# Rescheduling the ScalarE rounding of the shared-expert weight units over the first MoE steps of a gated two-stage MoE kernel

A Trainium2 kernel in raw Bass, reviewed for correctness before it was run.

## The reference

~~~python
import numpy as np
import jax
import jax.numpy as jnp
def _softmax(x, axis=-1):
    return jax.nn.softmax(x, axis=axis)
def _gelu(x):
    return jax.nn.gelu(x, approximate=True)
def _silu(x):
    return jax.nn.silu(x)
def _sigmoid(x):
    return jax.nn.sigmoid(x)
def _layernorm(x, axis=-1, eps=1e-05):
    m = jnp.mean(x, axis=axis, keepdims=True)
    v = jnp.var(x, axis=axis, keepdims=True)
    return (x - m) / jnp.sqrt(v + eps)
def _scatter_add(tgt, idx, src, axis=0):
    return tgt.at[idx].add(src)
def _segment_sum(src, seg, n):
    return jax.ops.segment_sum(src, seg, n)
kernel_name = 'mk_flamingo_gated_d1_seqx_r8_3665f5'
def setup_inputs(seed: int=0):
    np.random.seed(seed)
    _w = jnp.asarray
    def _rec_inputs():
        import jax
        import jax.numpy as jnp
        _rk = jax.random.key(seed)
        x = -0.000125 + 0.9999 * jax.random.normal(jax.random.fold_in(_rk, 1), (4, 256, 256), jnp.float32)
        _lenS = 256 - jax.random.randint(jax.random.fold_in(_rk, 7), (4,), 0, max(1, 256 // 4) + 1, jnp.int32)
        _lenS2 = 256 - jax.random.randint(jax.random.fold_in(_rk, 8), (4,), 0, max(1, 256 // 4) + 1, jnp.int32)
        itok_BxS_13_99985 = jax.random.randint(jax.random.fold_in(_rk, 11), (4, 256), 13, 99986, jnp.int32)
        _ctx_2048P = jax.random.normal(jax.random.fold_in(_rk, 12), (4, 16, 256), jnp.float32)
        _ctx_2048c = jax.random.dirichlet(jax.random.fold_in(_rk, 512), 0.3 * jnp.ones((16,), jnp.float32), (4, 256))
        _ctx_2048t = jnp.einsum('bsk,bkd->bsd', _ctx_2048c, _ctx_2048P)
        _ctx_2048t = _ctx_2048t * jax.lax.rsqrt(jnp.mean(jnp.square(_ctx_2048t)) + 1e-12) * 0.953939
        ctx_2048 = 6.82029e-06 + 0.0200006 * (_ctx_2048t + 0.3 * jax.random.normal(jax.random.fold_in(_rk, 612), (4, 256, 256), jnp.float32))
        _g = jax.random.normal(jax.random.fold_in(_rk, 9001), (2, 1), jnp.float32)
        _g = jnp.sign(_g) * jnp.maximum(jnp.abs(_g), 1.0) + (_g == 0) * 1.0
        g_xattn = _g[0]
        g_ffn = _g[1]
        return (x, itok_BxS_13_99985, ctx_2048, g_xattn, g_ffn)
    x, itok_BxS_13_99985, ctx_2048, g_xattn, g_ffn = _rec_inputs()
    def _L0_xattn_setup():
        import jax, jax.numpy as jnp
        import numpy as np
        B, S, D = (4, 512, 256)
        E = 4
        F = 1024 // E
        VOCAB = 12500
        key = jax.random.key(seed)
        k1, k2, k3, k4, k5 = jax.random.split(key, 5)
        hidden_states = jax.random.normal(k1, (B, S, D), dtype=jnp.float32)
        token_ids = jax.random.randint(k2, (B, S), 0, VOCAB, dtype=jnp.int64)
        Wg = jax.random.normal(k3, (E, F, D), dtype=jnp.float32) * 0.02
        Wu = jax.random.normal(k4, (E, F, D), dtype=jnp.float32) * 0.02
        Wd = jax.random.normal(k5, (E, D, F), dtype=jnp.float32) * 0.02
        return {'hidden_states': hidden_states, 'token_ids': token_ids, 'Wg': Wg, 'Wu': Wu, 'Wd': Wd}
    _L0_xattn_all = _L0_xattn_setup()
    _L0_xattn_in = {k: v for k, v in _L0_xattn_all.items() if k in ()}
    del _L0_xattn_all
    def _L0_ffn_setup():
        import jax, jax.numpy as jnp
        import numpy as np
        B, S, H = (4, 256, 256)
        E, I, IS = (16, 176, 704)
        TOP_K = 4
        NORM_TOPK_PROB = False
        def _routing_weights(x, router_w):
            logits = x @ router_w.T
            probs = jax.nn.softmax(logits.astype(jnp.float32), axis=-1)
            vals, idx = jax.lax.top_k(probs, TOP_K)
            if NORM_TOPK_PROB:
                vals = vals / jnp.sum(vals, axis=-1, keepdims=True)
            T = x.shape[0]
            w_dense = jnp.zeros((T, probs.shape[-1]), probs.dtype)
            w_dense = w_dense.at[jnp.arange(T)[:, None], idx].set(vals)
            return w_dense.astype(x.dtype)
        def _moe_experts(x, gate_w, up_w, down_w, w_dense):
            def body(acc, ew):
                gw, uw, dw, w = ew
                h = jax.nn.silu(x @ gw.T) * (x @ uw.T)
                return (acc + w[:, None] * (h @ dw.T), None)
            acc, _ = jax.lax.scan(body, jnp.zeros_like(x), (gate_w, up_w, down_w, w_dense.T))
            return acc
        key = jax.random.key(seed)
        ks = jax.random.split(key, 9)
        s = 0.02
        return {'hidden_states': jax.random.normal(ks[0], (B, S, H), jnp.float32), 'router_w': jax.random.normal(ks[1], (E, H), jnp.float32) * s, 'gate_w': jax.random.normal(ks[2], (E, I, H), jnp.float32) * s, 'up_w': jax.random.normal(ks[3], (E, I, H), jnp.float32) * s, 'down_w': jax.random.normal(ks[4], (E, H, I), jnp.float32) * s, 'shared_gate_w': jax.random.normal(ks[5], (IS, H), jnp.float32) * s, 'shared_up_w': jax.random.normal(ks[6], (IS, H), jnp.float32) * s, 'shared_down_w': jax.random.normal(ks[7], (H, IS), jnp.float32) * s, 'se_gate_w': jax.random.normal(ks[8], (1, H), jnp.float32) * s}
    _L0_ffn_all = _L0_ffn_setup()
    _L0_ffn_in = {k: v for k, v in _L0_ffn_all.items() if k in ('router_w', 'gate_w', 'up_w', 'down_w', 'shared_gate_w', 'shared_up_w', 'shared_down_w', 'se_gate_w')}
    del _L0_ffn_all
    return {'x': x, 'itok_BxS_13_99985': itok_BxS_13_99985, 'ctx_2048': ctx_2048, 'g_xattn': g_xattn, 'g_ffn': g_ffn, 'L0_ffn_router_w': _L0_ffn_in['router_w'], 'L0_ffn_gate_w': _L0_ffn_in['gate_w'], 'L0_ffn_up_w': _L0_ffn_in['up_w'], 'L0_ffn_down_w': _L0_ffn_in['down_w'], 'L0_ffn_shared_gate_w': _L0_ffn_in['shared_gate_w'], 'L0_ffn_shared_up_w': _L0_ffn_in['shared_up_w'], 'L0_ffn_shared_down_w': _L0_ffn_in['shared_down_w'], 'L0_ffn_se_gate_w': _L0_ffn_in['se_gate_w']}
def reference(x, itok_BxS_13_99985, ctx_2048, g_xattn, g_ffn, L0_ffn_router_w, L0_ffn_gate_w, L0_ffn_up_w, L0_ffn_down_w, L0_ffn_shared_gate_w, L0_ffn_shared_up_w, L0_ffn_shared_down_w, L0_ffn_se_gate_w):
    import jax
    import jax.numpy as jnp
    def _L0_xattn_ref(hidden_states, token_ids, Wg, Wu, Wd):
        import jax, jax.numpy as jnp
        import numpy as np
        B, S, D = (4, 512, 256)
        E = 4
        F = 1024 // E
        VOCAB = 12500
        tokens_per_expert = VOCAB // E
        tid = jnp.clip(token_ids, 0, VOCAB - 1)
        expert_ids = jnp.minimum(tid // tokens_per_expert, E - 1)
        out = jnp.zeros_like(hidden_states)
        for e in range(E):
            g = jax.nn.silu(jnp.einsum('bsd,fd->bsf', hidden_states, Wg[e]))
            u = jnp.einsum('bsd,fd->bsf', hidden_states, Wu[e])
            y = jnp.einsum('bsf,df->bsd', g * u, Wd[e])
            out = jnp.where((expert_ids == e)[..., None], y, out)
        return out
    def _L0_ffn_ref(hidden_states, router_w, gate_w, up_w, down_w, shared_gate_w, shared_up_w, shared_down_w, se_gate_w):
        import jax, jax.numpy as jnp
        import numpy as np
        B, S, H = (4, 256, 256)
        E, I, IS = (16, 176, 704)
        TOP_K = 4
        NORM_TOPK_PROB = False
        def _routing_weights(x, router_w):
            logits = x @ router_w.T
            probs = jax.nn.softmax(logits.astype(jnp.float32), axis=-1)
            vals, idx = jax.lax.top_k(probs, TOP_K)
            if NORM_TOPK_PROB:
                vals = vals / jnp.sum(vals, axis=-1, keepdims=True)
            T = x.shape[0]
            w_dense = jnp.zeros((T, probs.shape[-1]), probs.dtype)
            w_dense = w_dense.at[jnp.arange(T)[:, None], idx].set(vals)
            return w_dense.astype(x.dtype)
        def _moe_experts(x, gate_w, up_w, down_w, w_dense):
            def body(acc, ew):
                gw, uw, dw, w = ew
                h = jax.nn.silu(x @ gw.T) * (x @ uw.T)
                return (acc + w[:, None] * (h @ dw.T), None)
            acc, _ = jax.lax.scan(body, jnp.zeros_like(x), (gate_w, up_w, down_w, w_dense.T))
            return acc
        b, s, h = hidden_states.shape
        x = hidden_states.reshape(-1, h)
        w_dense = _routing_weights(x, router_w)
        moe_out = _moe_experts(x, gate_w, up_w, down_w, w_dense)
        shared = jax.nn.silu(x @ shared_gate_w.T) * (x @ shared_up_w.T) @ shared_down_w.T
        shared = jax.nn.sigmoid(x @ se_gate_w.T) * shared
        return (moe_out + shared).reshape(b, s, h)
    x = x + jnp.tanh(g_xattn[0]) * _L0_xattn_ref(_layernorm(x, axis=-1), itok_BxS_13_99985, ctx_2048, ctx_2048, ctx_2048)
    x = x + jnp.tanh(g_ffn[0]) * _L0_ffn_ref(_layernorm(x, axis=-1), L0_ffn_router_w, L0_ffn_gate_w, L0_ffn_up_w, L0_ffn_down_w, L0_ffn_shared_gate_w, L0_ffn_shared_up_w, L0_ffn_shared_down_w, L0_ffn_se_gate_w)
    return x
_drawn_inputs = setup_inputs
def setup_inputs(seed=0):
    import zlib
    import numpy as np
    out = dict(_drawn_inputs(seed))
    spreads = {}
    factors = {'L0_ffn_router_w': 8.0,
     'L0_ffn_gate_w': 8.0,
     'L0_ffn_up_w': 8.0,
     'L0_ffn_down_w': 8.0,
     'L0_ffn_shared_gate_w': 4.228,
     'L0_ffn_shared_up_w': 4.207,
     'L0_ffn_shared_down_w': 4.196,
     'L0_ffn_se_gate_w': 8.0}
    for name, (base, spread) in spreads.items():
        noise = np.random.default_rng([zlib.crc32(name.encode()), seed]).standard_normal(out[name].shape)
        drawn = base * np.exp(spread * noise) if base else spread * noise
        out[name] = jnp.asarray(drawn.astype(out[name].dtype))
    for name, factor in factors.items():
        out[name] = (out[name] * factor).astype(out[name].dtype)
    return out
~~~

## The kernel before

This version passed the check below.

Parts that the change does not touch are left out, as marked.

~~~python
from contextlib import ExitStack
import concourse.bass as bass
from concourse import mybir
P = 128
D = 256
KD = D // P
NT = 8
TOK = NT * P
E1, E2, TOPK = 4, 16, 4
I2 = 176
IB = I2 - P
LO = 64
CH = 4
CA = CH - 1
T1 = NT + E1 - 1
T2 = (TOPK * TOK + E2 * (P - 1)) // P
J1, J2 = T1 + 1, T2 + 1
BEFORE = NT // 2
N2 = T1 + CA * NT + BEFORE
N3 = N2 + T2
N = N3 + NT - BEFORE
GB = T1 + NT
YB = T1 + NT + BEFORE
LATE = E2 - TOPK + 1
G = 4
EARLY = G + NT
RING = 8
S1 = 6
WARM = 20
VOCAB = 12500
EPS = 1e-5
NZ = E2 + 2
GU, DA, DB1, DB2 = 0, 4 * 2 * I2, 4 * 2 * I2 + 2 * D, 4 * 2 * I2 + 3 * D
SLOT = 4 * 2 * I2 + 4 * D
RAW = 2 * 2 * I2 + 2 * D
SB = 2
SHARED_SLOT = [12, 13, 14, 16]
ALU = mybir.AluOpType
ACT = mybir.ActivationFunctionType
AX = mybir.AxisListType
F32 = mybir.dt.float32
F32R = mybir.dt.float32r
I32 = mybir.dt.int32
C_TRI, C_ONE, C_IOTA, C_ROW1, C_ROW2 = 0, P, 2 * P, 3 * P, 3 * P + NT
C_BEFORE = C_ROW2 + TOPK * NT
C_THR = C_BEFORE + E2 * E2
C_START = C_THR + S1
C_END = C_START + J2
R_RANK, R_TOT, R_INV = 160, 288, 432
def f32(ap):
    return ap.bitcast(F32)
def moe_kernel(nc, x, tok, gates, ctx_w, units, router, const_a, const_b, out):
    xn_d = nc.dram_tensor("xn_d", (TOK, D), F32).ap()
    y_d = nc.dram_tensor("y_d", ((TOPK * NT + T2) * P, D), F32).ap()
    with ExitStack() as ctx:
        used = [0]
        total = nc.sbuf_bytes_remaining // 64 * 64 - 64
        first = -(-nc.sbuf_base // 32) * 32
        ctx.enter_context(nc.sbuf_tensor("arena", [P, total // 4], F32))
        def at(name, shape, offset, dt=F32):
            return nc.alloc_sbuf_tensor_at(name, shape, dt, offset=first + offset)
        def sb(name, shape, dt=F32):
            size = 4
            for s in shape[1:]:
                size *= s
            here, used[0] = used[0], used[0] + -(-size // 32) * 32
            assert used[0] <= total, (name, used[0], total)
            return at(name, shape, here, dt)
        W = sb("W", [P, E2 + 1, SLOT], F32R)
        stage = sb("stage", [P, SB, RAW])
        xT = sb("xT", [P, NT, 2, KD * P], F32R)
        xs = sb("xs", [P, NT, D])
        xg = sb("xg", [P, G, D])
        act = sb("act", [P, 2, D])
        hid = sb("hid", [P, 2, D])
        hT = sb("hT", [P, 2, 5, P], F32R)
        ysb = sb("ysb", [P, 4, D])
        ca = sb("ca", [P, P + 1 + J2])
        rraw = sb("rraw", [P, KD, NZ])
        rw = sb("rw", [P, 2, KD * NZ], F32R)
        tsb = sb("tsb", [P, NT], I32)
        gsb = sb("gsb", [P, 2])
        tg = sb("tg", [P, 2])
        stats = sb("stats", [P, NT, 6])
        mv = sb("mv", [P, 2, NT, 2])
        half = sb("half", [P, 1])
        rstd = sb("rstd", [P, 2, NT])
        shift = sb("shift", [P, 2, NT])
        mask = sb("mask", [P, J1])
        wk = sb("wk", [P, TOPK, NT])
        wse = sb("wse", [P, NT])
        gidx = sb("gidx", [P, NT], I32)
        gidx2 = sb("gidx2", [P, J2], I32)
        didx = sb("didx", [P, J2], I32)
        tile1 = sb("tile1", [P, 2, J1], I32)
        etile = sb("etile", [P, J2], I32)
        ident = ca[:, 0:P]
        lane = ca[:, P:P + 1]
        cw = at("cw", [P, E1, 2, KD * D], 8 * SLOT * 4, F32R)
        off = [10 * SLOT * 4]
        def tmp(name, shape, dt=F32):
            size = 4
            for s in shape[1:]:
                size *= s
            here, off[0] = off[0], off[0] + -(-size // 32) * 32
            assert off[0] <= 12 * SLOT * 4
            return at(name, shape, here, dt)
        cb = tmp("cb", [P, C_END])
        cr = tmp("cr", [P, 2, P], F32R)
        oh = tmp("oh", [P, TOPK, NT * E2])
        best = tmp("best", [P, NT, 8])
        which = tmp("which", [P, NT, 8], mybir.dt.uint32)
        lg = tmp("lg", [P, NT, E2 + TOPK + 1])
        pr = tmp("pr", [P, NT, E2 + TOPK + 1])
        eq2 = tmp("eq2", [P, NT * E2])
        eq = tmp("eq", [P, NT * E2])
        sel = tmp("sel", [P, NT * E2], F32R)
        key = tmp("key", [P, NT * E2])
        cum = tmp("cum", [P, E2 * E2])
        mx = tmp("mx", [P, NT])
        lt = tmp("lt", [P, NT, S1], F32R)
        starts = tmp("starts", [P, S1])
        sm = tmp("sm", [P, 4, J1])
        sm3 = tmp("sm3", [P, J1, E1 - 1])
        cnt = tmp("cnt", [P, 2, E2])
        cnti = tmp("cnti", [P, 2, E2], I32)
        posi = tmp("posi", [P, TOPK * NT], I32)
        posj = tmp("posj", [P, TOPK * NT], I32)
        start = tmp("start", [P, TOPK * NT])
        started = tmp("started", [E2, J2], F32R)
        bm = tmp("bm", [P, 2, NT // 2, P], F32R)
        am = tmp("am", [P, 2, NT // 2, J2], F32R)
        inv = tmp("inv", [P, 2, J2])
        xn = at("xn", [P, NT, D], 15 * SLOT * 4)
        fin = at("fin", [P, NT, TOPK, D], 0)
        diag = at("diag", [P, 2, TOPK, P], 4 * SLOT * 4)
        def bank(name):
            return ctx.enter_context(nc.psum_tensor(name, [P, 512], F32))
        psR = bank("psR")
        psX = bank("psX")
        psG = [bank(f"psG{i}") for i in range(2)]
        psH = [bank(f"psH{i}") for i in range(2)]
        psYb = [bank(f"psY{i}") for i in range(2)]
        def psY(y):
            return psYb[y % 2][:, 0:D]
        def sem(name):
            return ctx.enter_context(nc.semaphore(name))
        s_tok, s_cb, s_gate, s_ca, s_rw = (sem(n) for n in ("tok_in", "const_b_in", "gates_in", "const_a_in", "router_in"))
        s_stage = [sem(f"stage_in{i}") for i in range(SB)]
        s_x = [sem(f"token_tile_in{i}") for i in range(NT)]
        s_cr = sem("routing_consts_rounded")
        s_rwhi, s_rwlo = sem("router_hi"), sem("router_lo")
        s_whi, s_wlo, s_wlo_pool = sem("unit_hi"), sem("unit_lo"), sem("unit_lo_by_pool")
        s_tanh = sem("tanh_done")
        s_v = sem("vector_chain")
        s_sel, s_rank = sem("selection_ready"), sem("ranks_done")
        s_ab, s_inv = sem("one_hots_ready"), sem("inverse_step_done")
        s_idx, s_pairs = sem("token_order_ready"), sem("first_moe_steps_ready")
        s_half, s_var, s_rstd = sem("exponent_set"), sem("variance_ready"), sem("rstd_ready")
        s_shift, s_shift2 = sem("shift_ready"), sem("second_shift_ready")
        s_xs = [sem(f"residual_started{i}") for i in range(NT)]
        s_xn1, s_xn = sem("first_normed"), sem("second_normed")
        s_xnd = sem("normed_stored")
        s_zero = sem("packed_gap_zeroed")
        s_started, s_count = sem("experts_started"), sem("started_experts_counted")
        s_idx2, s_et = sem("sorted_rows_known"), sem("tile_experts_ready")
        s_early = [sem(f"early_rows_in{i}") for i in range(EARLY)]
        s_gath = [sem(f"sorted_rows_in{i}") for i in range(RING)]
        s_scat = [sem(f"y_scattered{i}") for i in range(4)]
        s_fin = [sem(f"results_in{i}") for i in range(NT)]
        s_out = sem("out_stored")
        s_xt, s_xhi, s_xlo = sem("x_transposed"), sem("xT_hi"), sem("xT_lo")
        s_mm1, s_act, s_hid = sem("inner_done"), sem("silu_done"), sem("hidden_ready")
        s_ht, s_hthi, s_htlo = sem("hidden_transposed"), sem("hT_hi"), sem("hT_lo")
        s_mm2 = sem("outer_done")
        s_yacc = sem("outer_added")
        s_ysb = sem("y_copied")
        s_lgt, s_sub, s_exp = sem("logits_done"), sem("logits_shifted"), sem("exp_done")
        s_diag, s_sum = sem("diagonals_ready"), sem("results_summed")
        s_comb = sem("combined")
        block = ctx.enter_context(nc.Block())
        NU = 2 + CH + E2
        def second(n):
            return N2 <= n < N3
        def shared_step(n):
            s = n - T1 if n < N2 else n - T1 - T2
            return (s % CA, s // CA) if s < CA * NT else (CA, s - CA * NT)
        def y_group(n):
            if n < T1:
                return n
            if second(n):
                return YB + n - N2
            c, t = shared_step(n)
            return T1 + t if c < CA else T1 + NT + t + (T2 if n >= N3 else 0)
        def y_edges(n):
            if n < T1 or second(n):
                return True, True
            c, _ = shared_step(n)
            return c in (0, CA), c >= CA - 1
        def x_group(n):
            if n < T1:
                return n
            return GB + n - N2 if second(n) else T1 + shared_step(n)[1]
        def x_slot(g):
            if g < T1:
                return NT - 3 + g % 3
            return g - T1 if g < GB else (g - GB) % 2
        def x_at(n):
            if n == 0:
                return [1, 2]
            if n < GB - 2:
                return [n + 2]
            return [GB + n + 2 - N2] if second(n + 2) else []
        def last_use(g):
            before = [n for n in range(N3) if x_group(n) < g and x_slot(x_group(n)) == x_slot(g)]
            return max(before) if before else None
        def wait_y_read(eng, y):
            if YB <= y < YB + T2:
                eng.wait_ge(s_ysb, y - YB + 1)
            else:
                eng.wait_ge(s_yacc, y + 1 - (T2 if y > YB else 0))
        def rows_of(j):
            if j < EARLY:
                return xn[:, j - G, :] if j >= G else xg[:, j, :]
            i = (j - EARLY) % RING
            return xg[:, i, :] if i < G else f32(xT[:, 2 + (i - G) // 2, (i - G) % 2, :])
        def rows_sem(j):
            return (s_early[j], 16) if j < EARLY else (s_gath[(j - EARLY) % RING], 16 * ((j - EARLY) // RING + 1))
        RANKS_AT, INVERSE_AT = 10, 15
        SPLIT_AT = {-1: [0, 1, 2], 1: [3], 4: [4], 7: [5], 10: [6], T1: [7], T1 + 2: [8], T1 + 4: [9], T1 + 6: [10],
                    T1 + 8: [11], T1 + 11: [12], T1 + 14: [13], T1 + 17: [14], T1 + 20: [15], T1 + 23: [16],
                    T1 + 24: [17], T1 + 26: [18]}
        POOL_LO = [0, 2, 3, 4, 5, 6, 7, 8, 9, 10, 11, 12, 13, 14, 15]
        HI_AT = {n - 2 + m: (u, m) for n, u in ((4, 4), (7, 5), (10, 6)) for m in range(3)}
        LATE_AT = {N2 + 6 * i + m + (1 if i < 2 else 2): (2 + CH + LATE + i, m) for i in range(TOPK - 1) for m in range(3)}
        HI_AT.update(LATE_AT)
        LO_AT = {n + 3: part for n, part in LATE_AT.items()}
        def wait_unit(eng, u):
            if u in POOL_LO:
                eng.wait_ge(s_wlo_pool, POOL_LO.index(u) + 1)
            else:
                eng.wait_ge(s_wlo, u - sum(p < u for p in POOL_LO) + 1)
        def unit_slot(u):
            return SHARED_SLOT[u - 2] if u < 2 + CH else u - 2 - CH
        BY_PE = range(1, NT, 2)
        def mid(ap, n, m):
            return ap.rearrange("p (o m) -> p o m", o=1).to_broadcast([P, n, m])
        def last(ap, n, m):
            return ap.rearrange("p (n o) -> p n o", o=1).to_broadcast([P, n, m])
        def lo_parts(u):
            st = stage[:, u % SB, :]
            if u < 2:
                w = cw[:, 2 * u:2 * u + 2, :, :]
                return [(w[:, :, 1, :], w[:, :, 0, :], st[:, 0:2 * KD * D].rearrange("p (e n) -> p e n", e=2))]
            w, g = W[:, unit_slot(u), :], KD * 2 * I2
            return [(w[:, g:2 * g], w[:, 0:g], st[:, 0:g]),
                    (w[:, DA + D:DA + 2 * D], w[:, DA:DA + D], st[:, g:g + D]),
                    (w[0:IB, DB2:DB2 + D], w[0:IB, DB1:DB1 + D], st[0:IB, g + D:RAW])]
        def wait_slot_free(eng, u):
            slot = unit_slot(u)
            if u < 2 + CH:
                return
            if slot in (8, 9):
                eng.wait_ge(s_mm2, T1)
            if slot in SHARED_SLOT:
                eng.wait_ge(s_mm2, T1 + CA * (NT - 1) + SHARED_SLOT.index(slot) + 1)
            if slot in (10, 11):
                eng.wait_ge(s_idx2, 1)
            if slot == 15:
                eng.wait_ge(s_xt, GB + EARLY)
        @block.sync
        def _(sp):
            def load_unit(u):
                if u >= SB:
                    wait_unit(sp, u - SB)
                if u < 2:
                    sp.dma_start(stage[:, u, 0:2 * KD * D], ctx_w[u]).then_inc(s_stage[u % SB], 16)
                else:
                    sp.dma_start(stage[:, u % SB, :], units[u - 2]).then_inc(s_stage[u % SB], 16)
            sp.dma_start(tsb[:, :], tok).then_inc(s_tok, 16)
            sp.dma_start(cb[:, :], const_b).then_inc(s_cb, 16)
            sp.dma_start(ca[:, :], const_a).then_inc(s_ca, 16)
            sp.dma_start(gsb[:, :], gates).then_inc(s_gate, 16)
            sp.dma_start(rraw[:, :, :], router).then_inc(s_rw, 16)
            for u in range(NU):
                load_unit(u)
            sp.wait_ge(s_mm2, N3)
            for i in range(4):
                sp.wait_ge(s_scat[i], 16 * len(range(i, T2, 4)))
            yv = y_d[0:TOPK * TOK, :].rearrange("(k t p) d -> t p k d", k=TOPK, p=P)
            for t in range(NT):
                sp.dma_start(fin[:, t, :, :], yv[t]).then_inc(s_fin[t], 16)
        @block.gpsimd
        def _(pool):
            def rsqrt(h, t):
                pool.wait_ge(s_var, h * NT + t + 1)
                pool.tensor_tensor(rstd[:, h, t:t + 1], mv[:, h, t, 1:2], half[:, :], ALU.pow).then_inc(s_rstd, 1)
            def gather_tokens(t):
                pool.indirect_dma_start(xn[:, t, :], None, x, bass.IndirectOffsetOnAxis(ap=gidx[:, t:t + 1], axis=0)).then_inc(s_x[t], 16)
            def split_lo(u):
                pool.wait_ge(s_whi, u + 1)
                for dst, hi, src in lo_parts(u):
                    ins = pool.tensor_tensor(dst, src, f32(hi), ALU.subtract)
                ins.then_inc(s_wlo_pool, 1)
            def gather_sorted(j):
                if j >= EARLY + RING:
                    pool.wait_ge(s_xt, GB + j - RING + 1)
                elif j >= EARLY + G:
                    pool.wait_ge(s_mm1, N2)
                elif j >= EARLY:
                    pool.wait_ge(s_xt, GB + j - EARLY + 1)
                pool.indirect_dma_start(rows_of(j), None, xn_d, bass.IndirectOffsetOnAxis(ap=gidx2[:, j:j + 1], axis=0)).then_inc(rows_sem(j)[0], 16)
            def scatter(j):
                pool.wait_ge(s_ysb, j + 1)
                pool.indirect_dma_start(y_d, bass.IndirectOffsetOnAxis(ap=didx[:, j:j + 1], axis=0), ysb[:, j % 4, :], None).then_inc(s_scat[j % 4], 16)
            pool.memset(half[:, :], -0.5).then_inc(s_half, 1)
            pool.wait_ge(s_half, 1)
            split_lo(0)
            pool.wait_ge(s_idx, 1)
            for t in range(NT // 2):
                gather_tokens(t)
            rsqrt(0, 0)
            rsqrt(0, 1)
            gather_tokens(4)
            gather_tokens(5)
            rsqrt(0, 2)
            gather_tokens(6)
            gather_tokens(7)
            rsqrt(0, 3)
            split_lo(2)
            rsqrt(0, 4)
            rsqrt(0, 5)
            split_lo(3)
            rsqrt(0, 6)
            rsqrt(0, 7)
            for n in range(T1 + INVERSE_AT + 2 * TOPK):
                if 0 <= n - E1 - 1 < NT:
                    rsqrt(1, n - E1 - 1)
                for u in SPLIT_AT.get(n, []):
                    if u in POOL_LO and n > 1:
                        split_lo(u)
            pool.wait_ge(s_idx2, 1)
            pool.wait_ge(s_xnd, 16 * NT)
            pool.wait_ge(s_xt, GB)
            for j in range(EARLY):
                gather_sorted(j)
            for j in range(T2 + 4):
                if j < G:
                    gather_sorted(EARLY + j)
                    gather_sorted(EARLY + G + j)
                if EARLY + RING <= j + RING < T2:
                    gather_sorted(j + RING)
                if j >= 4:
                    scatter(j - 4)
            for t in range(NT):
                pool.wait_ge(s_comb, t + 1)
                pool.indirect_dma_start(out, bass.IndirectOffsetOnAxis(ap=gidx[:, t:t + 1], axis=0), xs[:, t, :], None).then_inc(s_out, 16)
            pool.wait_ge(s_out, 16 * NT)
        @block.scalar
        def _(a):
            def split_hi(u, parts=(0, 1, 2)):
                st, g = stage[:, u % SB, :], KD * 2 * I2
                if parts[0] == 0:
                    a.wait_ge(s_stage[u % SB], 16 * (u // SB + 1))
                    wait_slot_free(a, u)
                if u < 2:
                    a.activation(cw[:, 2 * u:2 * u + 2, 0, :], st[:, 0:2 * KD * D].rearrange("p (e n) -> p e n", e=2), ACT.Copy).then_inc(s_whi, 1)
                    return
                w = W[:, unit_slot(u), :]
                if 0 in parts:
                    a.activation(w[:, 0:g], st[:, 0:g], ACT.Copy)
                if 1 in parts:
                    a.activation(w[:, DA:DA + D], st[:, g:g + D], ACT.Copy)
                if 2 in parts:
                    a.activation(w[0:LO + IB, DB1:DB1 + D], st[0:LO + IB, g + D:RAW], ACT.Copy).then_inc(s_whi, 1)
            def x_hi(g):
                a.wait_ge(s_xt, g + 1)
                if last_use(g) is not None:
                    a.wait_ge(s_mm1, last_use(g) + 1)
                a.activation(xT[:, x_slot(g), 0, :], psX[:, 0:D], ACT.Copy).then_inc(s_xhi, 1)
            def silu(n):
                width = D if n < T1 else I2
                a.wait_ge(s_mm1, n + 1)
                if n >= 2:
                    a.wait_ge(s_hid, n - 1)
                a.activation(act[:, n % 2, 0:width], psG[n % 2][:, 0:width], ACT.Silu).then_inc(s_act, 1)
            def hT_hi(n):
                a.wait_ge(s_ht, n + 1)
                if n >= 2:
                    a.wait_ge(s_mm2, n - 1)
                u = n % 2
                if n < T1:
                    hi = hT[:, u, 0:4, :].rearrange("p (k h) n -> p k h n", h=2)[:, :, 0, :]
                    a.activation(hi, psH[u][:, 0:D].rearrange("p (k n) -> p k n", k=KD), ACT.Copy).then_inc(s_hthi, 1)
                else:
                    a.activation(hT[:, u, 0, :], psH[u][:, 0:P], ACT.Copy)
                    a.activation(hT[0:IB, u, 4, :], psH[u][0:IB, P:2 * P], ACT.Copy).then_inc(s_hthi, 1)
            def first_norm(n):
                if n == 0:
                    a.wait_ge(s_pairs, 1)
                t = a.value_load(tile1[0:1, 1, n:n + 1], min_val=0, max_val=NT - 1)
                a.wait_ge(s_shift, min(n + 1, NT))
                if n >= G:
                    a.wait_ge(s_xt, n - G + 1)
                a.activation(xg[:, n % G, :], xn[:, bass.ds(t, 1), :].rearrange("p o n -> p (o n)"), ACT.Identity,
                             bias=shift[:, 0, bass.ds(t, 1)], scale=rstd[:, 0, bass.ds(t, 1)]).then_inc(s_xn1, 1)
            def y_out(j):
                a.wait_ge(s_mm2, N2 + j + 1)
                if j >= 4:
                    a.wait_ge(s_scat[j % 4], 16 * (j // 4))
                a.activation(ysb[:, j % 4, :], psY(YB + j), ACT.Copy).then_inc(s_ysb, 1)
            a.wait_ge(s_cb, 16)
            a.activation(act[:, 0, 0:1], cb[:, 0:1], ACT.Silu)
            a.activation(cr[:, :, :].rearrange("p a n -> p (a n)"), cb[:, 0:2 * P], ACT.Copy).then_inc(s_cr, 1)
            a.wait_ge(s_gate, 16)
            a.activation(tg[:, :], gsb[:, :], ACT.Tanh).then_inc(s_tanh, 1)
            a.wait_ge(s_rw, 16)
            a.activation(rw[:, 0, :], rraw[:, :, :].rearrange("p k n -> p (k n)"), ACT.Copy).then_inc(s_rwhi, 1)
            split_hi(0)
            split_hi(1)
            split_hi(2)
            first_norm(0)
            x_hi(0)
            first_norm(1)
            first_norm(2)
            for n in range(N + 2):
                if n < N:
                    silu(n)
                if 1 <= n <= N:
                    hT_hi(n - 1)
                for g in x_at(n):
                    x_hi(g)
                if n < T1 - 3:
                    first_norm(n + 3)
# ... lines 435 to 446 left out
                if second(n - 2):
                    y_out(n - 2 - N2)
                for u in SPLIT_AT.get(n, []):
                    if (u, 0) not in HI_AT.values():
                        split_hi(u)
                if n in HI_AT:
                    u, m = HI_AT[n]
                    split_hi(u, (m,))
            a.wait_ge(s_mm2, N3)
# ... lines 456 to 462 left out
        def _(pe):
# ... lines 464 to 519 left out
            def outer(n):
# ... lines 521 to 533 left out
                R = LO + IB
# ... lines 535 to 614 left out
        def _(v):
# ... lines 616 to 804 left out
            for n in range(N + 2):
# ... lines 806 to 856 left out
                if s == INVERSE_AT + 2 * TOPK - 1:
                    sorted_rows()
                for u in SPLIT_AT.get(n, []):
                    if u not in POOL_LO and n >= 0:
                        split_lo(u)
# ... lines 862 to 875 left out
def kernel(x, itok_BxS_13_99985, ctx_2048, g_xattn, g_ffn, L0_ffn_router_w, L0_ffn_gate_w, L0_ffn_up_w,
# ... lines 877 to 921 left out
    for name, a in arrays.items():
        a = np.ascontiguousarray(a)
        feed[name] = a
        args.append(nc.dram_tensor(name, a.shape, mybir.dt.from_np(a.dtype), kind="ExternalInput").ap())
    args.append(nc.dram_tensor("out", (TOK, D), F32, kind="ExternalOutput").ap())
# ... lines 927 to 930 left out
~~~

## The change

Each weight unit is loaded raw, rounded to a float32r "hi" part on ScalarE, and given a "lo" remainder by GpSimd or VectorE. The change moves units 3, 4 and 5 to later steps of the first MoE and cuts unit 3's hi rounding, as those of units 4 and 5 already were, into three pieces, one per step, through `HI_AT`. Unit 6 goes back to a single rounding at step 10. The aim is to keep ScalarE from stalling the early SiLU, transpose and norm work behind one long weight copy.

~~~diff
--- before.py
+++ after.py
@@ -226,13 +226,13 @@
             return xg[:, i, :] if i < G else f32(xT[:, 2 + (i - G) // 2, (i - G) % 2, :])
         def rows_sem(j):
             return (s_early[j], 16) if j < EARLY else (s_gath[(j - EARLY) % RING], 16 * ((j - EARLY) // RING + 1))
         RANKS_AT, INVERSE_AT = 10, 15
-        SPLIT_AT = {-1: [0, 1, 2], 1: [3], 4: [4], 7: [5], 10: [6], T1: [7], T1 + 2: [8], T1 + 4: [9], T1 + 6: [10],
+        SPLIT_AT = {-1: [0, 1, 2], 3: [3], 5: [4], 8: [5], 10: [6], T1: [7], T1 + 2: [8], T1 + 4: [9], T1 + 6: [10],
                     T1 + 8: [11], T1 + 11: [12], T1 + 14: [13], T1 + 17: [14], T1 + 20: [15], T1 + 23: [16],
                     T1 + 24: [17], T1 + 26: [18]}
         POOL_LO = [0, 2, 3, 4, 5, 6, 7, 8, 9, 10, 11, 12, 13, 14, 15]
-        HI_AT = {n - 2 + m: (u, m) for n, u in ((4, 4), (7, 5), (10, 6)) for m in range(3)}
+        HI_AT = {n - 2 + m: (u, m) for n, u in ((3, 3), (5, 4), (8, 5)) for m in range(3)}
         LATE_AT = {N2 + 6 * i + m + (1 if i < 2 else 2): (2 + CH + LATE + i, m) for i in range(TOPK - 1) for m in range(3)}
         HI_AT.update(LATE_AT)
         LO_AT = {n + 3: part for n, part in LATE_AT.items()}
         def wait_unit(eng, u):
~~~

## The check

The check is the build for the chip, then a run in the instruction-level simulator with its race detector on. The run must end, and the outputs must be finite and agree with the reference within bounds. The ways it can end:

A. it passes
B. a data race: two accesses to the same memory (SBUF, PSUM or DRAM) that nothing orders, a PSUM bank conflict among them
C. a semaphore race: a wait that different increments can meet, or an increment or clear that is not ordered with a wait and can change what the wait sees
D. deadlock or hang: instructions wait on each other for ever, whether the build finds the cycle, the simulator stops, or the run times out
E. NaN or inf turns up in an output or on the way
F. wrong values: finite, but they differ from the reference by more than the check allows
G. a read of memory that was never written or still holds another tile's data, or an access out of bounds
H. the build refuses the kernel: no space, an operand or instruction that the hardware rules do not allow, or a check of the builder such as low-precision accumulation
I. the chip stops the program with an error

## The review, before the run

Constants: T1 = 11, N2 = 39, T2 = 47, NT = 8, SB = 2. The change touches only the two schedule tables. The risk lies in how ScalarE, GpSimd, VectorE and SP consume them.

**1. GpSimd's fixed place for unit 3 (least trusted).** GpSimd does not take unit 3's lo split from the table. Its prologue runs `split_lo(2)`, `rsqrt(0, 4)`, `rsqrt(0, 5)`, `split_lo(3)`, `rsqrt(0, 6)`, `rsqrt(0, 7)`. `split_lo(3)` opens with `pool.wait_ge(s_whi, u + 1)`, so it waits for `s_whi >= 4`.

Only ScalarE increments `s_whi` here. `split_hi(0)`, `split_hi(1)` and `split_hi(2)` before the loop bring it to 3.
- Before the change, `1: [3]` ran unit 3 whole at n = 1, which gave 4.
- After it, `(3, 0)` is in `HI_AT.values()`, so the whole split is skipped. Pieces 0 and 1 run at n = 1 and 2, and neither increments; only the branch `if 2 in parts` carries `.then_inc(s_whi, 1)`. The fourth increment therefore comes at the end of trip n = 3 at the earliest.

Within trip n = 3, ScalarE runs `first_norm(n + 3)` = `first_norm(6)` before it reaches the `HI_AT` code. That call waits `a.wait_ge(s_shift, min(n + 1, NT))`, which is `s_shift >= 7`. The seventh shift needs the seventh rstd. The vector body is not shown, but this wait is all that orders the activation's `scale=rstd[...]` read after GpSimd's write, so shift must follow rstd. The seventh rstd is `rsqrt(0, 6)`, queued on GpSimd behind `split_lo(3)`.

The cycle is:
- ScalarE at `first_norm(6)` waits for `s_shift` 7.
- VectorE waits for `s_rstd` 7.
- GpSimd at `split_lo(3)` waits for `s_whi` 4.
- ScalarE would post that only after `first_norm(6)`.

Each engine's stream is in order and nothing else raises these counts, so the run stops.

**2. Key collision in `HI_AT`.** The keys are n − 2 + m. Unit 3 takes 1, 2, 3 and unit 4 takes 3, 4, 5. Key 3 is written twice and `(4, 0)` replaces `(3, 2)`. Piece 2 of unit 3 is never emitted: its DB1 block in slot 13 stays unwritten, and `s_whi` is one short from then on. The fourth increment moves to n = 5, so the cycle above is firmer. Had the run gone on, `split_lo(3)` would read unwritten SBUF, and later `s_whi` waits would be one short.

**3. Unit 3 split twice on GpSimd.** The loop guard is `if u in POOL_LO and n > 1`. Under key 1, unit 3 was excluded because the prologue handles it. Under key 3 it passes, so `split_lo(3)` is issued again and `s_wlo_pool` gains an extra count. `wait_unit(eng, 4)` could then pass before unit 4's lo exists, and SP could overwrite a stage still in use. This is also later than the stall.

**Checked and sound up to the stall:**
- Stage load: `split_hi(3, (0,))` waits `s_stage[1] >= 32`. SP's load of unit 3 waits for unit 1's lo from VectorE, as before.
- Slots: `wait_slot_free` returns at once for u < 6. Slots 13, 14 and 16 hold no overlay (`cw` in 8–9, temporaries in 10–11, `xn` from 15).
- Late units: `LATE_AT` starts at N2 + 1 = 40, so it does not collide with the new keys, and `LO_AT` is built from it alone.
- Unit 6: no longer in `HI_AT`, so it is split whole at n = 10 with a single increment.
- PSUM banks, shapes, dtypes and operand alignment are unchanged, so nothing new faces the build.
- Earlier trips: `first_norm(3)` to `first_norm(5)` need at most six shifts, whose rstds GpSimd supplies before `split_lo(3)`.

The unwritten read and the early releases lie behind the blocked instruction and cannot be reached first.

A 1%, B 3%, C 2%, D 88%, E 1%, F 1%, G 3%, H 1%, I 0%.

Forecast: D.

## The result

The version deadlocked.

~~~text
DeadlockException: Deadlock detected!
simulate(): machine quiescent with 18 timeline(s) still parked — deadlock:
  core 0 I-124: parked on SemWait { wait: SyncWait { sync_type: semaphore, id: 120, ant_name: Some("unit_lo_by_pool"), wait_mode: sem_ge_imm, wait_value: Some(3), wait_reg: None }, receive_overhead_ns: 0 }
  core 0 I-218: parked on SemWait { wait: SyncWait { sync_type: semaphore, id: 118, ant_name: Some("unit_hi"), wait_mode: sem_ge_imm, wait_value: Some(4), wait_reg: None }, receive_overhead_ns: 35 }
  core 0 I-219: parked on DeviceAcquire { device: Engine { engine: Pool, component: WAIT_STAGE }, role: OTHER, parts: DeviceParts { mask: 65535, mode: 0 } }
  core 0 I-220: parked on DeviceAcquire { device: Engine { engine: Pool, component: WAIT_STAGE }, role: OTHER, parts: DeviceParts { mask: 65535, mode: 0 } }
  core 0 I-222: parked on DeviceAcquire { device: Engine { engine: Pool, component: WAIT_STAGE }, role: OTHER, parts: DeviceParts { mask: 65535, mode: 0 } }
  core 0 I-224: parked on DeviceAcquire { device: Engine { engine: Pool, component: WAIT_STAGE }, role: OTHER, parts: DeviceParts { mask: 65535, mode: 0 } }
  core 0 I-226: parked on DeviceAcquire { device: Engine { engine: Pool, component: WAIT_STAGE }, role: OTHER, parts: DeviceParts { mask: 65535, mode: 0 } }
  core 0 I-227: parked on DeviceAcquire { device: Engine { engine: Pool, component: WAIT_STAGE }, role: OTHER, parts: DeviceParts { mask: 65535, mode: 0 } }
  core 0 I-228: parked on DeviceAcquire { device: Engine { engine: Pool, component: WAIT_STAGE }, role: OTHER, parts: DeviceParts { mask: 65535, mode: 0 } }
  core 0 I-230: parked on DeviceAcquire { device: Engine { engine: Pool, component: WAIT_STAGE }, role: OTHER, parts: DeviceParts { mask: 65535, mode: 0 } }
  core 0 I-236: parked on DeviceAcquire { device: Engine { engine: Pool, component: ISSUE_QUEUE }, role: OTHER, parts: DeviceParts { mask: 65535, mode: 0 } }
  core 0 I-2370: parked on SemWait { wait: SyncWait { sync_type: semaphore, id: 142, ant_name: Some("first_normed"), wait_mode: sem_ge_imm, wait_value: Some(7), wait_reg: None }, receive_overhead_ns: 12 }
  core 0 I-7204: parked on SemWait { wait: SyncWait { sync_type: semaphore, id: 131, ant_name: Some("rstd_ready"), wait_mode: sem_ge_imm, wait_value: Some(7), wait_reg: None }, receive_overhead_ns: 7 }
  core 0 I-7206: parked on DeviceAcquire { device: Engine { engine: DVE, component: WAIT_STAGE }, role: OTHER, parts: DeviceParts { mask: 65535, mode: 0 } }
  core 0 I-902: parked on SemWait
~~~

## The repair

A later version passed the same check. Against the failing version:

~~~diff
--- before.py
+++ after.py
@@ -24,19 +24,19 @@
 LATE = E2 - TOPK + 1
 G = 4
 EARLY = G + NT
 RING = 8
 S1 = 6
 WARM = 20
 VOCAB = 12500
 EPS = 1e-5
 NZ = E2 + 2
-GU, DA, DB1, DB2 = 0, 4 * 2 * I2, 4 * 2 * I2 + 2 * D, 4 * 2 * I2 + 3 * D
+DA, DB1, DB2 = 4 * 2 * I2, 4 * 2 * I2 + 2 * D, 4 * 2 * I2 + 3 * D
 SLOT = 4 * 2 * I2 + 4 * D
 RAW = 2 * 2 * I2 + 2 * D
 SB = 2
 SHARED_SLOT = [12, 13, 14, 16]
 ALU = mybir.AluOpType
 ACT = mybir.ActivationFunctionType
 AX = mybir.AxisListType
 F32 = mybir.dt.float32
 F32R = mybir.dt.float32r
@@ -221,23 +221,23 @@
                 eng.wait_ge(s_yacc, y + 1 - (T2 if y > YB else 0))
         def rows_of(j):
             if j < EARLY:
                 return xn[:, j - G, :] if j >= G else xg[:, j, :]
             i = (j - EARLY) % RING
             return xg[:, i, :] if i < G else f32(xT[:, 2 + (i - G) // 2, (i - G) % 2, :])
         def rows_sem(j):
             return (s_early[j], 16) if j < EARLY else (s_gath[(j - EARLY) % RING], 16 * ((j - EARLY) // RING + 1))
         RANKS_AT, INVERSE_AT = 10, 15
-        SPLIT_AT = {-1: [0, 1, 2], 3: [3], 5: [4], 8: [5], 10: [6], T1: [7], T1 + 2: [8], T1 + 4: [9], T1 + 6: [10],
+        SPLIT_AT = {-1: [0, 1, 2], 1: [3], 4: [4], 7: [5], 10: [6], T1: [7], T1 + 2: [8], T1 + 4: [9], T1 + 6: [10],
                     T1 + 8: [11], T1 + 11: [12], T1 + 14: [13], T1 + 17: [14], T1 + 20: [15], T1 + 23: [16],
                     T1 + 24: [17], T1 + 26: [18]}
         POOL_LO = [0, 2, 3, 4, 5, 6, 7, 8, 9, 10, 11, 12, 13, 14, 15]
-        HI_AT = {n - 2 + m: (u, m) for n, u in ((3, 3), (5, 4), (8, 5)) for m in range(3)}
+        HI_AT = {n - 2 + m: (u, m) for n, u in ((4, 4), (7, 5)) for m in range(3)}
         LATE_AT = {N2 + 6 * i + m + (1 if i < 2 else 2): (2 + CH + LATE + i, m) for i in range(TOPK - 1) for m in range(3)}
         HI_AT.update(LATE_AT)
         LO_AT = {n + 3: part for n, part in LATE_AT.items()}
         def wait_unit(eng, u):
             if u in POOL_LO:
                 eng.wait_ge(s_wlo_pool, POOL_LO.index(u) + 1)
             else:
                 eng.wait_ge(s_wlo, u - sum(p < u for p in POOL_LO) + 1)
         def unit_slot(u):
@@ -321,20 +321,20 @@
                 gather_tokens(t)
             rsqrt(0, 0)
             rsqrt(0, 1)
             gather_tokens(4)
             gather_tokens(5)
             rsqrt(0, 2)
             gather_tokens(6)
             gather_tokens(7)
             rsqrt(0, 3)
+            rsqrt(0, 4)
             split_lo(2)
-            rsqrt(0, 4)
             rsqrt(0, 5)
             split_lo(3)
             rsqrt(0, 6)
             rsqrt(0, 7)
             for n in range(T1 + INVERSE_AT + 2 * TOPK):
                 if 0 <= n - E1 - 1 < NT:
                     rsqrt(1, n - E1 - 1)
                 for u in SPLIT_AT.get(n, []):
                     if u in POOL_LO and n > 1:
~~~

## Which parts matter

Each of these was run through the same check:

- the repair without its part at lines 33 to 33 (from `GU, DA, DB1, DB2 = 0, 4 * 2 * I2, 4 * 2 * I2 + 2 * D, 4 * 2 * I2 + 3 *`) of the failing version: passed the check
- the repair without its part at lines 330 to 331 (from `split_lo(2)`) of the failing version: passed the check
- only the part of the repair at lines 33 to 33 (from `GU, DA, DB1, DB2 = 0, 4 * 2 * I2, 4 * 2 * I2 + 2 * D, 4 * 2 * I2 + 3 *`) of the failing version: deadlocked, as before
- only the part of the repair at lines 230 to 230 (from `SPLIT_AT = {-1: [0, 1, 2], 3: [3], 5: [4], 8: [5], 10: [6], T1: [7], T`) of the failing version: deadlocked, as before
- only the part of the repair at lines 234 to 234 (from `HI_AT = {n - 2 + m: (u, m) for n, u in ((3, 3), (5, 4), (8, 5)) for m `) of the failing version: deadlocked, as before
- only the part of the repair at lines 330 to 331 (from `split_lo(2)`) of the failing version: deadlocked, as before

## Why

**The fault.** ScalarE's fourth `s_whi` increment now comes too late for the fixed place that GpSimd gives unit 3's lo split. Each of the two schedule lines is enough to cause this:

- `SPLIT_AT = {-1: [0, 1, 2], 3: [3], ...` moves unit 3 off key 1.
- `HI_AT = {... ((3, 3), (5, 4), (8, 5)) ...}` cuts it into pieces keyed 1, 2 and 3. Unit 4's keys are 3, 4 and 5, so `(4, 0)` replaces `(3, 2)` at key 3.

**Order on each engine.**

1. GpSimd's prologue issues `rsqrt(0, 0)` to `rsqrt(0, 5)`, then `split_lo(3)`, then `rsqrt(0, 6)`. Six increments of `s_rstd` stand ahead of `split_lo(3)`, and the seventh stands behind it. `split_lo(3)` waits for `s_whi` 4.
2. ScalarE raises `s_whi` to 3 with units 0, 1 and 2. Trips 1 and 2 run pieces 0 and 1 of unit 3, which do not increment. Trip 3 skips the whole split, because `(3, 0)` is in `HI_AT.values()`. The next increment in code order is piece 2 of unit 4 in trip 5.
3. In trip 3, before any split code, ScalarE calls `first_norm(6)`. The prologue calls 0, 1 and 2, and trips 0, 1 and 2 call 3, 4 and 5. `first_norm(6)` waits for `s_shift` 7.
4. VectorE waits for `s_rstd` 7. Its code is left out, but the message shows a wait for that count next to a parked DVE entry.

So ScalarE waits for VectorE's seventh shift, VectorE for GpSimd's seventh rstd, and GpSimd for ScalarE's fourth `unit_hi`. That fourth increment lies after `first_norm(6)`.

**The message.** `unit_hi` 4 is `split_lo(3)`, with a row of Pool instructions parked behind it. `rstd_ready` 7 stands beside a parked DVE entry. `first_normed` 7 is the increment that `first_norm(6)` would make. `unit_lo_by_pool` 3 is unit 3's lo part (`POOL_LO.index(3) + 1`). It fits SP's `load_unit(5)`, a victim rather than a link of the cycle.

**The repair.** The `SPLIT_AT` and `HI_AT` lines cure it. Unit 3 is again split whole in trip 1, after `first_norm(4)`. That call needs only five shifts, and all of them come from rsqrts queued ahead of `split_lo(3)`. The keys 2–4 and 5–7 no longer collide. Key 1 also fails the guard `n > 1`, so GpSimd splits unit 3 once.

Both lines are needed, since each alone still deadlocked:

- With only `SPLIT_AT` restored, `(3, 0)` is still in `HI_AT`, so the whole split in trip 1 is skipped and piece 2 is still lost.
- With only `HI_AT` restored, there is no collision, but unit 3 is split whole in trip 3, still after `first_norm(6)`.

The second run, read with the code, shows that the late trip is enough by itself. The key collision is a second fault and not a necessary one for the deadlock.

**Not part of it.** Dropping the name `GU` does nothing to the fault: the repair passes without it, and it alone deadlocks. Moving `rsqrt(0, 4)` ahead of `split_lo(2)` is the same on both counts; it leaves `rsqrt(0, 6)` behind `split_lo(3)`.

**Not settled.** The two schedule lines with neither of the other parts were not run, though the repair passed without either one of those parts. The printed message breaks off, so no line shows ScalarE parked on `shift_ready`. The messages of the partial runs are not shown. Moving `split_lo(3)` behind `rsqrt(0, 7)` was not run; by the code it would leave the lost piece and the doubled split. What those two would have done past the stall was not run either.

## On a chip

The same semaphore waits in the same instruction streams would stop a chip too, and the execute would hang until its timeout. This rests on the code and on the Trainium skill's page "Debugging Trainium Hangs", which lists an unsatisfiable set of semaphore waits among the causes of a kernel-level hang; no chip run is shown.

## The review in hindsight

The review was right in letter and cause. The deciding step was to notice that "GpSimd does not take unit 3's lo split from the table" and then to place `rsqrt(0, 6)` behind `split_lo(3)` and the fourth `s_whi` increment behind `first_norm(6)`. The message shows two of the links it named, `unit_hi` 4 and `rstd_ready` 7.

It also kept the key collision apart from the cycle and said that the collision only made it "firmer". The run with only `HI_AT` restored bears this out: no key collides there and it still deadlocks.

It inferred that VectorE's shift must follow the rstd without seeing that code, and said so. Its claims on the doubled `split_lo(3)` and the unwritten DB1 block agree with the code but lie past the stall, so no run tests them. No real flaw is found.

## What to carry to other kernels

When a schedule table moves work on one engine, look for engines that consume that work at a hard-coded place instead of through the table. Write down what each in-order queue holds before and after the wait, and check that the producer's increment does not sit behind something the waiter supplies later. When work is cut into pieces and only the last piece increments, check that the last piece is still emitted: in a dict built from overlapping ranges the later entry silently replaces the earlier one.
